# A change to a kernel

A Trainium2 kernel in raw Bass. Each change is traced through the code before it is run; then its result is given, and at the end why.

## The inputs

From the reference program:

~~~python
kernel_name = 'mk_gnn_ffn_d1_gnn_r8_297c6f'
~~~

The reference program's inputs, by name, type and shape:

~~~text
x: float32 [12500, 256]
src: int32 [200000]
dst: int32 [200000]
edge_weight: float32 [200000]
L0_gnn_weight: float32 [256, 256]
L0_gnn_b: float32 [256]
L0_ffn_gamma: float32 [256]
L0_ffn_beta: float32 [256]
L0_ffn_Wr: float32 [256, 8]
L0_ffn_br: float32 [8]
L0_ffn_W1: float32 [8, 256, 512]
L0_ffn_b1: float32 [8, 512]
L0_ffn_W2: float32 [8, 512, 256]
L0_ffn_b2: float32 [8, 256]
~~~

## The kernel

This version passes the check below. Parts that the changes do not touch are left out, as marked.

~~~python
from contextlib import ExitStack
import concourse.bass as bass
from concourse import mybir
F32 = mybir.dt.float32
I32 = mybir.dt.int32
U32 = mybir.dt.uint32
BF16 = mybir.dt.bfloat16
F16 = mybir.dt.float16
ALU = mybir.AluOpType
ACT = mybir.ActivationFunctionType
AX_X = mybir.AxisListType.X
P = 128
NODES, D = 12500, 256
EDGES = 200000
EXPERTS, HID = 8, 512
EPS = 1e-5
NT = -(-NODES // P)
TAIL = NODES - (NT - 1) * P
KD, KH = D // P, HID // P
PER = 16
COLS = NT * PER
# ... lines 22 to 24 left out
BINS = NT + 1
GRP = 4
GRPS = PER // GRP
CHAINS = 2 * GRP
STEPS = -(-((EDGES + NT * (P - 1)) // P) // (2 * PER)) * 2
SLOTT = STEPS * PER
# ... lines 31 to 33 left out
EROWS = 2 * P
NE = (2 * NODES + EXPERTS * (EROWS - 1)) // EROWS
# ... lines 36 to 39 left out
LANES = 7
TURNS = NT // LANES
assert TURNS * LANES == NT and TURNS % 2 == 0
HL = 2 * D
WSCALE = 64.0
HUGE = 3.0e38
def done(steps, name, i):
    return i * len(steps) + steps.index(name) + 1
def rounds(eng, n, body):
    body(0)
    with eng.Fori(1, n - 1) as i:
        body(i)
    body(n - 1)
def is_first(i):
    return isinstance(i, int) and i == 0
def is_last(i, n):
    return isinstance(i, int) and i == n - 1
LN_DVE = ("stats", "aggr", "rstd", "norm")
# ... lines 58 to 67 stand in the diff
    edges_sorted = nc.dram_tensor("edges_sorted", (NSLOT, 4), I32).ap()
    x1_rows = nc.dram_tensor("x1_rows", (NT * P, D), F32).ap()
    xn_rows = nc.dram_tensor("xn_rows", (NT * P, HL), F16).ap()
    expert_in = nc.dram_tensor("expert_in", (NE * EROWS, HL), F16).ap()
    expert_out = nc.dram_tensor("expert_out", (NE * EROWS, D), F32).ap()
    with ExitStack() as ctx:
        def sb(name, shape, dt=F32):
            return ctx.enter_context(nc.sbuf_tensor(name, shape, dt))
        def sem(name):
            return ctx.enter_context(nc.semaphore(name))
        def sem2(name):
            return [sem(f"{name}{i}") for i in range(2)]
        acc = sb("acc", [P, NT, D])
        flat = acc[:, :, :].rearrange("p t d -> p (t d)")
        wsize = EXPERTS * KD * HID // 2
        w1h, w1l = (flat[:, k * wsize:(k + 1) * wsize].bitcast(F16)
                    .rearrange("p (e k n) -> p e k n", e=EXPERTS, k=KD) for k in range(2))
        w2h, w2l = (flat[:, k * wsize:(k + 1) * wsize].bitcast(F16)
                    .rearrange("p (e k n) -> p e k n", e=EXPERTS, k=KH) for k in range(2, 4))
        b2_sb = flat[:, 4 * wsize:4 * wsize + EXPERTS * D].rearrange("p (e n) -> p e n", e=EXPERTS)
        assert 4 * wsize + EXPERTS * D <= NT * D
        csize = 2 * LANES * D
        got1, got2, x1_in, summed = (flat[:, k * csize:(k + 1) * csize]
# ... lines 91 to 97 stand in the diff
        late = recs_f.rearrange("p t w -> p (t w)")
        y_rt, xn_rt, xnT_rt = (late[:, k * LANES * D:(k + 1) * LANES * D].rearrange("p (s n) -> p s n", s=LANES)
                               for k in range(3))
# ... lines 101 to 103 left out
        ex_xT = late[:, 0:4 * EROWS].bitcast(F16).rearrange("p (s n) -> p s n", s=2)
        ex_hh, ex_hl = (late[:, 4 * EROWS * (1 + k):4 * EROWS * (2 + k)].bitcast(F16)
# ... lines 106 to 108 left out
        ramp = sb("ramp", [P, SLOTT])
        past = sb("past", [P, SLOTT], BF16)
        zeros = sb("zeros", [P, ZROWS * D])
        tri = sb("tri", [P, P], BF16)
        rest = sb("rest", [P, P], BF16)
        ones = sb("ones", [P, P], BF16)
        onesf = sb("onesf", [P, P])
        ident = sb("ident", [P, P])
        ident16 = sb("ident16", [P, P], F16)
        valid = sb("valid", [P, 1])
        eps = sb("eps", [P, 1])
        gw_sb = sb("gw_sb", [P, KD, D])
        gb_sb = sb("gb_sb", [P, D])
        gamma_sb = sb("gamma_sb", [P, D])
# ... lines 123 to 130 stand in the diff
        pairs_in = rows_flat[:, 0:2 * LANES * D].bitcast(F16).rearrange("p (b s n) -> p b s n", b=2, s=LANES)
        ex_h = rows_flat[:, 0:8 * EROWS].rearrange("p (s n) -> p s n", s=2)
        ex_y = rows_flat[:, 8 * EROWS:12 * EROWS].rearrange("p (s h n) -> p s h n", s=2, h=2)
        ex_x = rows_flat[:, 12 * EROWS:16 * EROWS].bitcast(F16).rearrange("p (s h n) -> p s h n", s=2, h=2)
        totals, base = (rows_flat[:, k * CHAINS * BINS:(k + 1) * CHAINS * BINS]
                        .rearrange("p (c b) -> p c b", c=CHAINS) for k in range(2))
        binsum = sb("binsum", [P, BINS])
        bintile_i = sb("bintile_i", [P, BINS], I32)
# ... lines 139 to 142 left out
        pos = sb("pos", [P, 2, PER])
# ... lines 144 to 149 left out
        stats = sb("stats", [P, 2, 6])
# ... lines 151 to 153 left out
        normed = sb("normed", [P, 2, D])
        normedT = sb("normedT", [P, 2, D])
        h_out = sb("h_out", [P, 2, D])
        rec_in = sb("rec_in", [P, 2, PER, 4], I32)
        rec_in_f = rec_in[:, :, :, :].bitcast(F32)
        pick = sb("pick", [P, 4, P])
# ... lines 160 to 165 stand in the diff
        picked = sb("picked", [P, NT])
        b1_rows = sb("b1_rows", [EXPERTS * KH, P])
        b1T = sb("b1T", [P, EXPERTS * KH])
# ... lines 169 to 177 left out
        tile_expert = sb("tile_expert", [1, NE], I32)
        dn = sb("dn", [P, NT])
        den = sb("den", [P, NT])
        slot_st = sb("slot_st", [P, 2, LANES, 2], I32)
        bank = [ctx.enter_context(nc.psum_tensor(f"bank{i}", [P, 512], F32)) for i in range(8)]
# ... lines 183 to 189 stand in the diff
        s_hot, s_hist = sem("s_hot"), sem("s_hist")
        s_mid, s_base, s_based, s_colT, s_ends, s_tbl = (sem(n) for n in (
            "s_mid", "s_base", "s_based", "s_colT", "s_ends", "s_tbl"))
        s_rank, s_read, s_count, s_red, s_pos = (sem(n) for n in (
            "s_rank", "s_read", "s_count", "s_red", "s_pos"))
        s_scat = sem2("s_scat")
        s_xin, s_ln_dve, s_ln_act, s_ln_pe, s_hst = (sem2(n) for n in (
            "s_xin", "s_ln_dve", "s_ln_act", "s_ln_pe", "s_hst"))
        s_recin = sem2("s_recin")
        s_row = [sem(f"s_row{k}") for k in range(PER)]
# ... lines 200 to 205 stand in the diff
        s_slots, s_etab = sem("s_slots"), sem("s_etab")
        s_pin, s_st_dve, s_disp = sem2("s_pin"), sem2("s_st_dve"), sem2("s_disp")
# ... lines 208 to 215 stand in the diff
            eng.wait_ge(s, value)
            eng.sem_inc(s_held[which], 1)
        def loads(eng, ap, top):
            return nc.values_load_multi_w_load_instructions(
                ap, engines=(eng.engine,), min_val=0, max_val=top, skip_runtime_bounds_check_because="a table of the program's own")[1]
        x_rows = x
        NP_ = NT // 2
# ... lines 223 to 225 left out
        def _(sp):
            def spread(ap, dst_sb, s):
                full = (P - 1) * COLS
                sp.dma_start(dst_sb[0:P - 1, :], ap[0:full].rearrange("(p t) -> p t", t=COLS)).then_inc(s, 16)
# ... lines 230 to 246 left out
            for k in range(NE * EROWS // (P * ZROWS)):
                sp.dma_start(zgrid[:, k * zn:(k + 1) * zn],
                             zeros[:, :].bitcast(F16)).then_inc(s_zeroed, 16)
            def node_tile(i):
                for sub in range(2):
                    t = 2 * i + sub
                    n = TAIL if is_last(i, NP_) and sub else P
                    if not is_first(i):
                        sp.wait_ge(s_ln_dve[sub], done(LN_DVE, "norm", i - 1))
                    sp.dma_start(xin[0:n, sub, :], x_rows[bass.ds(t * P, n), :]).then_inc(s_xin[sub], 16)
                for sub in range(2):
                    t = 2 * i + sub
                    sp.wait_ge(s_ln_act[sub], done(LN_ACT, "h", i))
                    sp.dma_start(h_rows[bass.ds(t * P, P), :], h_out[:, sub, :]).then_inc(s_hst[sub], 16)
            rounds(sp, NP_, node_tile)
            for sub in range(2):
                sp.wait_ge(s_scat[sub], 16 * PER * NP_)
            def sorted_step(i):
                for sub in range(2):
                    step = 2 * i + sub
                    if not is_first(i):
                        sp.wait_ge(s_sum, PER * (step - 1))
                    sp.dma_start(rec_in[:, sub, :, :],
                                 grid[:, bass.ds(step * PER, PER), :]).then_inc(s_recin[sub], 16)
            rounds(sp, STEPS // 2, sorted_step)
            x1_grid = x1_rows.rearrange("(t p) d -> p t d", p=P)
            xn_grid = xn_rows.rearrange("(t p) d -> p t d", p=P)
            sp.wait_ge(s_acc, SLOTT)
            for k in range(LANES):
# ... lines 276 to 282 stand in the diff
            def dispatch_turns(i):
                for b in range(2):
                    if not is_first(i):
                        sp.wait_ge(s_disp[b], 32 * LANES * i)
                    sp.dma_start(pairs_in[:, b], xn_grid[:, bass.ds(LANES * (2 * i + b), LANES), :])\
                        .then_inc(s_pin[b], 16)
            rounds(sp, TURNS // 2, dispatch_turns)
            for b in range(2):
                sp.wait_ge(s_disp[b], 32 * LANES * (TURNS // 2))
# ... lines 292 to 303 stand in the diff
                        .then_inc(s_exst[sub], 16)
            rounds(sp, NE // 2, expert_step)
            for sub in range(2):
                sp.wait_ge(s_exst[sub], 16 * (NE // 2))
            out_full = out[0:(NT - 1) * P, :].rearrange("(t p) d -> p t d", p=P)
            def combine_turns(i):
                for b in range(2):
                    if not is_first(i):
# ... lines 312 to 314 left out
                for b in range(2):
                    n = LANES - 1 if is_last(i, TURNS // 2) and b else LANES
                    sp.wait_ge(s_cdve[b], 2 * LANES * (i + 1))
                    sp.dma_start(out_full[:, bass.ds(LANES * (2 * i + b), n), :], summed[:, b, 0:n, :])\
                        .then_inc(s_out[b], 16)
            rounds(sp, TURNS // 2, combine_turns)
            sp.dma_start(out[(NT - 1) * P:NODES, :], summed[0:TAIL, 1, LANES - 1, :]).then_inc(s_out[1], 16)
            sp.wait_ge(s_out[0], 16 * (TURNS // 2))
            sp.wait_ge(s_out[1], 16 * (TURNS // 2) + 16)
        @block.gpsimd
# ... lines 325 to 330 stand in the diff
            g.memset(valid[:, :], 1.0).then_inc(s_const, 1)
            pool.wait_ge(s_const, 5)
            g.affine_select(out=tri[:, :], in_=tri[:, :], compare_op=ALU.is_gt, fill=0.0, base=0,
                            pattern=[[1, P]], channel_multiplier=-1).then_inc(s_const, 1)
            g.affine_select(out=rest[:, :], in_=rest[:, :], compare_op=ALU.is_ge, fill=0.0, base=0,
                            pattern=[[-1, P]], channel_multiplier=1).then_inc(s_const, 1)
            g.affine_select(out=ident[:, :], in_=ident[:, :], compare_op=ALU.not_equal, fill=1.0, base=0,
                            pattern=[[-1, P]], channel_multiplier=1).then_inc(s_const, 1)
            g.affine_select(out=valid[:, :], in_=valid[:, :], compare_op=ALU.is_ge, fill=0.0, base=TAIL - 1,
                            pattern=[[0, 1]], channel_multiplier=-1).then_inc(s_const, 1)
# ... lines 341 to 353 left out
            for sub in range(2):
                pool.wait_ge(s_hst[sub], 16 * NP_)
# ... lines 356 to 369 left out
            def dispatch_turns(i):
                for b in range(2):
                    held(pool, "pool", s_pin[b], 16 * (i + 1))
                    held(pool, "pool", s_st_dve[b], i + 1)
                    for k in range(LANES):
                        n = TAIL if is_last(i, TURNS // 2) and b and k == LANES - 1 else P
                        for c in range(2):
                            pool.indirect_dma_start(
# ... lines 378 to 380 left out
                                bounds_check=NE * EROWS - 1, oob_is_err=False).then_inc(s_disp[b], 16)
            rounds(pool, TURNS // 2, dispatch_turns)
            for sub in range(2):
                pool.wait_ge(s_exst[sub], 16 * (NE // 2))
            def fetch_turns(i):
                for b in range(2):
                    held(pool, "pool", s_cidx[b], i + 1)
                    for k in range(LANES):
                        n = TAIL if is_last(i, TURNS // 2) and b and k == LANES - 1 else P
                        for c, got in enumerate((got1, got2)):
                            pool.indirect_dma_start(
                                out=got[0:n, b, k, :], out_offset=None, in_=expert_out[:, :],
                                in_offset=bass.IndirectOffsetOnAxis(ap=slot_st[0:n, b, k, c:c + 1], axis=0),
                                bounds_check=NE * EROWS - 1, oob_is_err=False).then_inc(s_cg[b], 16)
            rounds(pool, TURNS // 2, fetch_turns)
        @block.tensor
        def _(pe):
# ... lines 398 to 414 stand in the diff
            for q in range(4):
# ... lines 416 to 428 stand in the diff
                for k in range(KD):
                    last = nc.tensor.transpose(bank[2 + sub][:, k * P:(k + 1) * P],
                                               normed[:, sub, k * P:(k + 1) * P], ident[:, :])
                last.then_inc(s_ln_pe[sub], 1)
            def ln_h(i, sub):
                pe.wait_ge(s_ln_act[sub], done(LN_ACT, "nT", i))
                for k in range(KD):
                    last = mm(bank[4 + sub][:, 0:D], normedT[:, sub, k * P:(k + 1) * P], gw_sb[:, k, :],
                              start=(k == 0), stop=(k == KD - 1))
                last.then_inc(s_ln_pe[sub], 1)
            pe.wait_ge(s_b1, 16)
            nc.tensor.transpose(bank[7][:, 0:EXPERTS * KH], b1_rows[:, :], ident[0:EXPERTS * KH, 0:EXPERTS * KH])\
                .then_inc(s_b1T, 1)
            pe.wait_ge(s_par, 16 * 6)
# ... lines 443 to 456 stand in the diff
                ln_T(i, 1)
                ln_h(i, 1)
            rounds(pe, NP_, sort_step)
            for sub in range(2):
                pe.wait_ge(s_ln_act[sub], done(LN_ACT, "h", NP_ - 1))
            def sum_step(i):
                for sub in range(2):
                    for k in range(PER):
# ... lines 465 to 472 left out
            def router_turn(i):
                pe.wait_ge(s_rt_dve, done(RT_DVE, "xn", i))
                for k in range(LANES):
                    if not is_first(i):
                        pe.wait_ge(s_rtT_act, LANES * i - LANES + k + 1)
                    for c in range(KD):
                        last = nc.tensor.transpose(bank[k][:, c * P:(c + 1) * P],
                                                   xn_rt[:, k, c * P:(c + 1) * P], ident[:, :])
                    last.then_inc(s_rtT_pe, 1)
                for k in range(LANES):
# ... lines 483 to 487 left out
                    for c in range(KD):
                        last = mm(bank[7][:, 0:EXPERTS], xnT_rt[:, k, c * P:(c + 1) * P], wr_sb[:, c, :],
                                  start=(c == 0), stop=(c == KD - 1))
                    last.then_inc(s_lg_pe, 1)
# ... lines 492 to 498 left out
            for q in range(2):
                last = mm(bank[2 + q][:, 0:half], ones[:, :], ch[:, q * half:(q + 1) * half], start=True, stop=True)
            last.then_inc(s_chp, 1)
            pe.wait_ge(s_ec, 1)
            mm(bank[6][0:EXPERTS, 0:1], eend[0:1, 0:EXPERTS], onesf[0:1, 0:1], start=True, stop=True).then_inc(s_ecs, 1)
            pe.wait_ge(s_etp, 1)
            mm(bank[7][0:1, 0:NE], ones[0:EXPERTS, 0:1], past[0:EXPERTS, 0:NE], start=True, stop=True).then_inc(s_ecs, 1)
            pe.wait_ge(s_wlow, 2 * EXPERTS)
            pe.wait_ge(s_etab, 1)
            def pairs_mm(dst_ap, left, right, first, last_one):
                for n, (a, b) in enumerate(((0, 0), (0, 1), (1, 0))):
# ... lines 510 to 517 stand in the diff
                    for h in range(2):
# ... lines 519 to 528 stand in the diff
                                 for t in (w1h, w1l)]
                            last = pairs_mm(bank[4 * sub + 1 + c // 2][:, c % 2 * EROWS:(c % 2 + 1) * EROWS],
# ... lines 531 to 536 stand in the diff
                        for c in range(KH):
                            at = c * EROWS + h * P
                            w = [t[:, bass.ds(exp[sub], 1), c, :].rearrange("p a n -> p (a n)")
                                 for t in (w2h, w2l)]
                            last = pairs_mm(bank[4 * sub + 3][:, h * D:(h + 1) * D],
                                            [ex_hh[:, sub, at:at + P], ex_hl[:, sub, at:at + P]], w,
                                            c == 0, c == KH - 1)
                    last.then_inc(s_ex_pe[sub], 1)
            rounds(pe, NE // 2, expert_step)
        @block.scalar
        def _(act):
            a = nc.scalar
            act.wait_ge(s_made, 7)
            def std_of(sub, s, wait_sem, value):
                act.wait_ge(wait_sem, value)
                a.activation(std[:, sub, :], mv[:, sub, 1:2], ACT.Sqrt, bias=eps[:, 0:1]).then_inc(s, 1)
            act.wait_ge(s_b1T, 1)
            a.copy(b1T[:, :], bank[7][:, 0:EXPERTS * KH]).then_inc(s_b1c, 1)
            def ln_tile(i):
                def take_T(sub):
                    act.wait_ge(s_ln_pe[sub], done(LN_PE, "nT", i))
                    a.copy(normedT[:, sub, :], bank[2 + sub][:, 0:D]).then_inc(s_ln_act[sub], 1)
                def take_h(sub):
                    if not is_first(i):
                        act.wait_ge(s_hst[sub], 16 * i)
                    act.wait_ge(s_ln_pe[sub], done(LN_PE, "h", i))
                    a.copy(h_out[:, sub, :], bank[4 + sub][:, 0:D]).then_inc(s_ln_act[sub], 1)
                std_of(0, s_ln_act[0], s_ln_dve[0], done(LN_DVE, "aggr", i))
                take_T(0)
                std_of(1, s_ln_act[1], s_ln_dve[1], done(LN_DVE, "aggr", i))
                take_h(0)
                take_T(1)
# ... lines 569 to 577 stand in the diff
                for k in range(LANES):
                    held(act, "act", s_lg_pe, LANES * i + k + 1)
                    a.copy(logits[:, bass.ds(LANES * i + k, 1), :].rearrange("p a e -> p (a e)"),
                           bank[7][:, 0:EXPERTS]).then_inc(s_lg_act, 1)
            rounds(act, TURNS, router_turn)
# ... lines 583 to 594 left out
            for e in range(EXPERTS):
                act.wait_ge(s_win[e % 2], 32 * (e // 2 + 1))
                for n, t in enumerate((w1h, w2h)):
                    a.activation(t[:, e].rearrange("p k n -> p (k n)"), w_in[:, e % 2, n, :], ACT.Copy,
                                 scale=WSCALE).then_inc(s_whigh, 1)
                if e + 2 < EXPERTS:
                    act.wait_ge(s_wlow, 2 * e + 2)
                    load_weights(e + 2)
# ... lines 603 to 613 stand in the diff
                        for c in range(2 * half, 2 * half + 2):
                            last = a.activation(ex_h[:, sub, c * EROWS:(c + 1) * EROWS],
                                                bank[4 * sub + 1 + half][:, c % 2 * EROWS:(c % 2 + 1) * EROWS],
# ... lines 617 to 622 stand in the diff
            v = nc.vector
            link_count = [0]
            def link(ins, s=s_mid):
                link_count[0] += 1
                ins.then_inc(s, 1)
                dve.wait_ge(s, link_count[0])
# ... lines 629 to 631 left out
            v.memset(ones[:, :], 1.0).then_inc(s_made, 1)
            v.memset(onesf[:, :], 1.0).then_inc(s_made, 1)
# ... lines 634 to 636 left out
            v.memset(fill_f[:, :, 1], 2.0 * P)
            v.memset(fill[:, :, 0], FAR).then_inc(s_zero, 1)
            dve.wait_ge(s_const, 1)
# ... lines 640 to 670 stand in the diff
            link(v.tensor_scalar(bintile_i[:, :], bintile_i[:, :], 7, None, ALU.arith_shift_right))
            link(v.tensor_copy(bintile[:, :], bintile_i[:, :]))
            link(v.tensor_tensor_scan(binend[:, :], onesf[:, 0:BINS], bintile[:, :], 0.0, ALU.mult, ALU.add))
            v.sem_inc(s_ends, 1)
            link(v.tensor_tensor(binsum[:, :], binend[:, :], bintile[:, :], ALU.subtract))
            link(v.tensor_scalar(base[:, 0, :], binsum[:, :], float(P), None, ALU.mult))
            for c in range(1, CHAINS):
                link(v.tensor_tensor(base[:, c, :], base[:, c - 1, :], totals[:, c - 1, :], ALU.add))
# ... lines 679 to 682 left out
            v.tensor_scalar(past[0:NT, :], ramp[0:NT, :], endcol[0:NT, 0:1], None, ALU.is_ge).then_inc(s_past, 1)
# ... lines 684 to 690 left out
            def positions(i, sub):
                t = 2 * i + sub
                dve.wait_ge(s_red, GRPS * t + GRPS)
                v.tensor_copy(pos_i[:, sub, :], pos[:, sub, :]).then_inc(s_pos, 1)
                dve.wait_ge(s_pos, done(POS, "int", t))
                v.tensor_scalar(pos_row[:, sub, :], pos_i[:, sub, :], P - 1, None, ALU.bitwise_and).then_inc(s_pos, 1)
                v.tensor_scalar(pos_col[:, sub, :], pos_i[:, sub, :], 7, None, ALU.arith_shift_right).then_inc(s_pos, 1)
                dve.wait_ge(s_pos, done(POS, "col", t))
                if not is_first(i):
                    dve.wait_ge(s_scat[sub], 16 * PER * i)
                v.scalar_tensor_tensor(out=addr[:, sub, :], in0=pos_row[:, sub, :], scalar=float(SLOTT),
                                       in1=pos_col[:, sub, :], op0=ALU.mult, op1=ALU.add).then_inc(s_pos, 1)
                v.tensor_copy(rec_out[:, sub, :, :], recs[:, bass.ds(PER * t, PER), :]).then_inc(s_pos, 1)
            def held_aggr(s, sub, value):
                held(dve, "dve", s, value)
                v.bn_aggr(mv[:, sub, :], stats[:, sub, :]).then_inc(s, 1)
            def sort_step(i):
# ... lines 708 to 735 stand in the diff
                    extract(3)
                    dve.wait_ge(s, done(LN_DVE, "rstd", i))
                    if not is_first(i):
                        dve.wait_ge(s_ln_pe[sub], done(LN_PE, "nT", i - 1))
                    v.tensor_scalar(normed[:, sub, :], xin[:, sub, :], mv[:, sub, 0:1], rstd[:, sub, 0:1],
                                    ALU.subtract, ALU.mult).then_inc(s, 1)
                    positions(i, sub)
            rounds(dve, NP_, sort_step)
            def make_pick(i, sub, k):
# ... lines 745 to 749 left out
                v.tensor_scalar(pick[:, k % 4, :], ramp[:, 0:P], rec_in_f[:, sub, k, 1:2],
                                rec_in_f[:, sub, k, 2:3], ALU.is_equal, ALU.mult).then_inc(s_pick, 1)
            def add_sum(i, sub, k, where):
# ... lines 753 to 757 left out
                v.tensor_tensor(place, place, bank[k % 4][:, 0:D], ALU.add).then_inc(s_acc, 1)
            def sum_step(i):
                for sub in range(2):
                    make_pick(i, sub, 0)
                    make_pick(i, sub, 1)
                    where = loads(dve, tile_bin[0:1, bass.ds(PER * (2 * i + sub), PER)], NT - 1)
                    for k in range(PER):
                        if k + 2 < PER:
                            make_pick(i, sub, k + 2)
                        add_sum(i, sub, k, where[k])
            dve.wait_ge(s_tbl, 8)
# ... lines 769 to 774 stand in the diff
                def lanes(name, one):
                    for k in range(LANES):
                        last = one(k)
# ... lines 778 to 812 stand in the diff
            numbers8 = em8[:, :].unsqueeze(1).broadcast_to([P, NT, EXPERTS])
            link(v.tensor_tensor(logits[:, :, :], logits[:, :, :],
                                 br_sb[:, :].unsqueeze(1).broadcast_to([P, NT, EXPERTS]), ALU.add))
            def largest(values, c, hot_c):
                link(v.tensor_reduce(vals[:, :, c], values, AX_X, ALU.max))
                link(v.tensor_tensor(hot_c, values, over_experts(vals[:, :, c]), ALU.is_equal))
                link(v.tensor_tensor(hot_c, hot_c, numbers8, ALU.mult))
# ... lines 820 to 825 left out
            v.tensor_tensor(dn[:, :], vals[:, :, 1], vals[:, :, 0], ALU.subtract).then_inc(s_exp, 1)
# ... lines 827 to 832 left out
            v.tensor_tensor(gate[:, :, 1], gate[:, :, 0], den[:, :], ALU.mult).then_inc(s_gate, 1)
# ... lines 834 to 873 left out
            for e in range(EXPERTS):
                for n, (high, low) in enumerate(((w1h, w1l), (w2h, w2l))):
                    dve.wait_ge(s_whigh, 2 * e + n + 1)
                    v.scalar_tensor_tensor(out=low[:, e].rearrange("p k n -> p (k n)"), in0=w_in[:, e % 2, n, :],
                                           scalar=WSCALE, in1=high[:, e].rearrange("p k n -> p (k n)"),
                                           op0=ALU.mult, op1=ALU.subtract).then_inc(s_wlow, 1)
# ... lines 880 to 888 left out
            def expert_step(i):
                exp = loads(dve, tile_expert[0:1, bass.ds(2 * i, 2)], EXPERTS - 1)
                for sub in range(2):
                    for half in range(2):
                        part = slice(half * 2 * EROWS, (half + 1) * 2 * EROWS)
                        dve.wait_ge(s_ex_act[sub], done(EX_ACT, ("gelu_a", "gelu_b")[half], i))
                        v.tensor_copy(ex_hh[:, sub, part], ex_h[:, sub, part]).then_inc(s_ex_dve[sub], 1)
                        dve.wait_ge(s_ex_dve[sub], done(EX_DVE, ("high_a", "high_b")[half], i))
                        v.tensor_tensor(ex_hl[:, sub, part], ex_h[:, sub, part], ex_hh[:, sub, part],
                                        ALU.subtract).then_inc(s_ex_dve[sub], 1)
                for sub in range(2):
                    if not is_first(i):
                        dve.wait_ge(s_exst[sub], 16 * i)
                    dve.wait_ge(s_ex_pe[sub], done(EX_PE, "down", i))
                    v.scalar_tensor_tensor(
                        out=ex_y[:, sub], in0=bank[4 * sub + 3][:, :].rearrange("p (h n) -> p h n", h=2),
                        scalar=1.0 / WSCALE, in1=b2_sb[:, bass.ds(exp[sub], 1), :].broadcast_to([P, 2, D]),
                        op0=ALU.mult, op1=ALU.add).then_inc(s_ex_dve[sub], 1)
            rounds(dve, NE // 2, expert_step)
            dve.wait_ge(s_gate, 1)
            for b in range(2):
                dve.wait_ge(s_disp[b], 32 * LANES * (TURNS // 2))
# ... lines 911 to 950 left out
~~~

## The check

Each version is built for the chip and then run in the instruction-level simulator with its race detector on. The run must end, and the outputs must be finite and agree with the reference within bounds. A version can fail by a data race, a semaphore race, a deadlock, NaN or inf, wrong values, a read of memory that it has not written, or a refusal by the build. The simulator fills memory that was never written with NaN and refuses most reads of bytes that still belong to an earlier tile.

## Change 1, to the kernel above

~~~diff
--- before.py
+++ after.py
@@ -58,10 +58,10 @@
 LN_ACT = ("std", "nT", "h")
 LN_PE = ("nT", "h")
 POS = ("int", "row", "col", "addr", "rec")
-RT_DVE = ("stats1", "aggr1", "rstd1", "y", "stats2", "aggr2", "rstd2", "scaled", "xn", "high", "low")
-RT_ACT = ("std1", "std2")
-EX_PE = ("xT", "up_a", "up_b", "down")
-EX_ACT = ("xT", "gelu_a", "gelu_b")
+RT_DVE = ("stats1", "aggr1", "rstd1", "shift1", "stats2", "aggr2", "scaled", "rstd2", "xn")
+RT_ACT = ("std1", "std2", "high")
+EX_PE = ("up_a", "up_b", "down")
+EX_ACT = ("gelu_a", "gelu_b")
 EX_DVE = ("high_a", "low_a", "high_b", "low_b", "y")
 def gnn_moe(nc, x, src, dst, edge_weight, gw, gb, gamma, beta, wr, br, w1, b1, w2, b2, out):
     h_rows = nc.dram_tensor("h_rows", (NT * P, D), F32).ap()
@@ -91,7 +91,7 @@
                                      .rearrange("p (b s n) -> p b s n", b=2, s=LANES) for k in range(4))
         recs = sb("recs", [P, COLS, 4], I32)
         recs_f = recs[:, :, :].bitcast(F32)
-        binf = recs_f[:, :, 3]
+        bins16 = sb("bins16", [P, COLS], BF16)
         src_sb, dst_sb = (flat[:, k * COLS:(k + 1) * COLS].bitcast(I32) for k in range(2))
         ew_sb = flat[:, 2 * COLS:3 * COLS]
         ramp_i = flat[:, 3 * COLS:3 * COLS + SLOTT].bitcast(I32)
@@ -123,8 +123,9 @@
         beta_sb = sb("beta_sb", [P, D])
         wr_sb = sb("wr_sb", [P, KD, EXPERTS])
         br_sb = sb("br_sb", [P, EXPERTS])
-        hot = sb("hot", [P, GRPS, GRP, BINS], BF16)
-        prod = sb("prod", [P, 2, GRP, BINS])
+        hot = sb("hot", [P, 2, BINS, PER], BF16)
+        numbers = sb("numbers", [P, BINS, PER], BF16)
+        prod = sb("prod", [P, 2, BINS, GRP])
         rows = sb("rows", [P, PER, D])
         rows_flat = rows[:, :, :].rearrange("p k d -> p (k d)")
         pairs_out = rows_flat[:, 0:LANES * D].bitcast(F16).rearrange("p (s n) -> p s n", s=LANES)
@@ -160,6 +161,7 @@
         stats_rt = sb("stats_rt", [P, LANES, 6])
         mv_rt = sb("mv_rt", [P, LANES, 2])
         std_rt = sb("std_rt", [P, LANES])
+        shift_rt = sb("shift_rt", [P, LANES])
         rstd_rt = sb("rstd_rt", [P, LANES])
         logits = sb("logits", [P, NT, EXPERTS])
         em8 = sb("em8", [P, EXPERTS])
@@ -183,7 +185,9 @@
         NG = GRP * BINS
         assert NG <= 512
         def counts(b):
-            return bank[b][:, 0:NG].rearrange("p (c b) -> p c b", c=GRP)
+            return bank[b][:, 0:NG].rearrange("p (b c) -> p b c", c=GRP)
+        def hot_of(sub, gidx):
+            return hot[:, sub, :, GRP * gidx:GRP * gidx + GRP]
         s_src, s_edge, s_par = sem("s_src"), sem("s_edge"), sem("s_par")
         s_const, s_made, s_recs = sem("s_const"), sem("s_made"), sem("s_recs")
         s_fill, s_zero, s_zeroed = sem("s_fill"), sem("s_zero"), sem("s_zeroed")
@@ -200,6 +204,7 @@
         s_pick, s_sum, s_acc = sem("s_pick"), sem("s_sum"), sem("s_acc")
         s_rt_dve, s_rt_act, s_rtT_pe, s_rtT_act, s_lg_pe, s_lg_act, s_x1st, s_xnst = (sem(n) for n in (
             "s_rt_dve", "s_rt_act", "s_rtT_pe", "s_rtT_act", "s_lg_pe", "s_lg_act", "s_x1st", "s_xnst"))
+        s_y, s_low = sem("s_y"), sem("s_low")
         s_b1, s_b1T, s_b1c, s_b2 = sem("s_b1"), sem("s_b1T"), sem("s_b1c"), sem("s_b2")
         s_ch, s_chp, s_m2, s_exp, s_ec, s_ecs, s_past, s_etp = (sem(n) for n in (
             "s_ch", "s_chp", "s_m2", "s_exp", "s_ec", "s_ecs", "s_past", "s_etp"))
@@ -208,8 +213,10 @@
         s_win, s_whigh, s_wlow = sem2("s_win"), sem("s_whigh"), sem("s_wlow")
         s_exin, s_ex_pe, s_ex_act, s_ex_dve, s_exst = (
             sem2("s_exin"), sem2("s_ex_pe"), sem2("s_ex_act"), sem2("s_ex_dve"), sem2("s_exst"))
+        s_exT_pe, s_exT_act = sem2("s_exT_pe"), sem2("s_exT_act")
         s_cx, s_cidx, s_cg, s_cdve, s_out = (sem2(n) for n in (
             "s_cx", "s_cidx", "s_cg", "s_cdve", "s_out"))
+        s_numbers = sem("s_numbers")
         s_gate, s_cleared = sem("s_gate"), sem("s_cleared")
         s_held = {n: sem(f"s_held_{n}") for n in ("pool", "act", "dve")}
         def held(eng, which, s, value):
@@ -276,7 +283,7 @@
                 sp.dma_start(x1_grid[:, k * TURNS:(k + 1) * TURNS, :],
                              acc[:, k * TURNS:(k + 1) * TURNS, :]).then_inc(s_x1st, 16)
             def router_turn(i):
-                sp.wait_ge(s_rt_dve, done(RT_DVE, "low", i))
+                sp.wait_ge(s_low, i + 1)
                 sp.dma_start(xn_grid[:, bass.ds(LANES * i, LANES), :], pairs_out).then_inc(s_xnst, 16)
             rounds(sp, TURNS, router_turn)
             sp.wait_ge(s_xnst, 16 * TURNS)
@@ -292,12 +299,15 @@
             sp.wait_ge(s_wlow, 2 * EXPERTS)
             in_grid = expert_in.rearrange("(t p) d -> p t d", p=P)
             out_grid = expert_out.rearrange("(t p) d -> p t d", p=P)
+            def load_rows(i, sub):
+                sp.dma_start(ex_x[:, sub], in_grid[:, bass.ds(2 * (2 * i + sub), 2), :]).then_inc(s_exin[sub], 16)
+            for sub in range(2):
+                load_rows(0, sub)
             def expert_step(i):
-                for sub in range(2):
-                    if not is_first(i):
-                        sp.wait_ge(s_ex_pe[sub], done(EX_PE, "xT", i - 1))
-                    sp.dma_start(ex_x[:, sub], in_grid[:, bass.ds(2 * (2 * i + sub), 2), :])\
-                        .then_inc(s_exin[sub], 16)
+                if not is_last(i, NE // 2):
+                    for sub in range(2):
+                        sp.wait_ge(s_exT_pe[sub], i + 1)
+                        load_rows(i + 1, sub)
                 for sub in range(2):
                     sp.wait_ge(s_ex_dve[sub], done(EX_DVE, "y", i))
                     sp.dma_start(out_grid[:, bass.ds(2 * (2 * i + sub), 2), :], ex_y[:, sub])\
@@ -325,6 +335,8 @@
         def _(pool):
             g = nc.gpsimd
             g.iota(ramp_i, [[1, SLOTT]], base=0, channel_multiplier=0).then_inc(s_const, 1)
+            g.iota(numbers[:, :, :], [[1, BINS], [0, PER]], base=0, channel_multiplier=0,
+                   allow_small_or_imprecise_dtypes=True).then_inc(s_numbers, 1)
             g.memset(tri[:, :], 1.0).then_inc(s_const, 1)
             g.memset(rest[:, :], 1.0).then_inc(s_const, 1)
             g.memset(ident[:, :], 0.0).then_inc(s_const, 1)
@@ -398,17 +410,20 @@
             mm = nc.tensor.matmul
             pe.wait_ge(s_made, 7)
             pe.wait_ge(s_const, 9)
-            def hist_step(t):
-                for gidx in range(GRPS):
-                    pe.wait_ge(s_hot, GRPS * t + gidx + 1)
-                    mm(counts(gidx % 2), ones[:, :], hot[:, gidx, :, :], start=is_first(t) and gidx < 2,
-                       stop=is_last(t, NT) and gidx >= GRPS - 2, skip_group_check=True).then_inc(s_hist, 1)
-            rounds(pe, NT, hist_step)
+            def hist_step(i):
+                for sub in range(2):
+                    pe.wait_ge(s_hot, 2 * i + sub + 1)
+                    for gidx in range(GRPS):
+                        last = mm(counts(gidx % 2), ones[:, :], hot_of(sub, gidx),
+                                  start=is_first(i) and sub == 0 and gidx < 2,
+                                  stop=is_last(i, NP_) and sub == 1 and gidx >= GRPS - 2, skip_group_check=True)
+                    last.then_inc(s_hist, 1)
+            rounds(pe, NP_, hist_step)
             pe.wait_ge(s_ends, 1)
             mm(bank[2][0:NT, 0:1], binend[0:1, 0:NT], onesf[0:1, 0:1], start=True, stop=True).then_inc(s_colT, 1)
             pe.wait_ge(s_base, 1)
             for b in range(2):
-                mm(counts(b), onesf[0:1, :], base[0:1, GRP * b:GRP * b + GRP, :], start=True, stop=False,
+                mm(counts(b), onesf[0:1, :], base[0:1, GRP * b:GRP * b + GRP, :].rearrange("p c b -> p b c"), start=True, stop=False,
                    skip_group_check=True).then_inc(s_based, 1)
             pe.wait_ge(s_past, 1)
             quarter = SLOTT // 4
@@ -416,13 +431,14 @@
                 mm(bank[3 + q][0:1, 0:quarter], ones[0:NT, 0:1], past[0:NT, q * quarter:(q + 1) * quarter],
                    start=True, stop=True).then_inc(s_tbl, 1)
             pe.wait_ge(s_tbl, 8)
-            def rank(t, gidx):
-                pe.wait_ge(s_hot, GRPS * NT + GRPS * t + gidx + 1)
-                mm(counts(gidx % 2), tri[:, :], hot[:, gidx, :, :], start=False, stop=False,
+            def rank(t, sub, gidx):
+                if gidx == 0:
+                    pe.wait_ge(s_hot, t + (NT + 1))
+                mm(counts(gidx % 2), tri[:, :], hot_of(sub, gidx), start=False, stop=False,
                    skip_group_check=True).then_inc(s_rank, 1)
-            def count(t, gidx):
+            def count(t, sub, gidx):
                 pe.wait_ge(s_read, GRPS * t + gidx + 1)
-                mm(counts(gidx % 2), rest[:, :], hot[:, gidx, :, :], start=False, stop=False,
+                mm(counts(gidx % 2), rest[:, :], hot_of(sub, gidx), start=False, stop=False,
                    skip_group_check=True).then_inc(s_count, 1)
             def ln_T(i, sub):
                 pe.wait_ge(s_ln_dve[sub], done(LN_DVE, "norm", i))
@@ -443,14 +459,14 @@
             def sort_step(i):
                 for sub in range(2):
                     t = 2 * i + sub
-                    rank(t, 0)
-                    rank(t, 1)
-                    count(t, 0)
-                    rank(t, 2)
-                    count(t, 1)
-                    rank(t, 3)
-                    count(t, 2)
-                    count(t, 3)
+                    rank(t, sub, 0)
+                    rank(t, sub, 1)
+                    count(t, sub, 0)
+                    rank(t, sub, 2)
+                    count(t, sub, 1)
+                    rank(t, sub, 3)
+                    count(t, sub, 2)
+                    count(t, sub, 3)
                     if sub == 0:
                         ln_T(i, 0)
                 ln_h(i, 0)
@@ -510,8 +526,7 @@
                     ins = mm(dst_ap, left[a], right[b], start=first and n == 0, stop=last_one and n == 2,
                              skip_group_check=True)
                 return ins
-            def expert_step(i):
-                exp = loads(pe, tile_expert[0:1, bass.ds(2 * i, 2)], EXPERTS - 1)
+            def turn_rows(i):
                 for sub in range(2):
                     bT = bank[4 * sub][:, :].bitcast(F16).rearrange("p (q h n) -> p q h n", q=4, h=2)
                     pe.wait_ge(s_exin[sub], 16 * (i + 1))
@@ -519,10 +534,13 @@
                         for q in range(4):
                             last = nc.tensor.transpose(bT[:, q, h, :], ex_x[:, sub, h, q * P:(q + 1) * P],
                                                        ident16[:, :])
-                    last.then_inc(s_ex_pe[sub], 1)
+                    last.then_inc(s_exT_pe[sub], 1)
+            turn_rows(0)
+            def expert_step(i):
+                exp = loads(pe, tile_expert[0:1, bass.ds(2 * i, 2)], EXPERTS - 1)
                 for sub in range(2):
                     xT = ex_xT[:, sub, :].rearrange("p (w k n) -> p w k n", w=2, k=KD)
-                    pe.wait_ge(s_ex_act[sub], done(EX_ACT, "xT", i))
+                    pe.wait_ge(s_exT_act[sub], i + 1)
                     for c in range(KH):
                         for k in range(KD):
                             w = [t[:, bass.ds(exp[sub], 1), k, c * P:(c + 1) * P].rearrange("p a n -> p (a n)")
@@ -531,6 +549,8 @@
                                             w, [xT[:, 0, k, :], xT[:, 1, k, :]], k == 0, k == KD - 1)
                         if c % 2:
                             last.then_inc(s_ex_pe[sub], 1)
+                if not is_last(i, NE // 2):
+                    turn_rows(i + 1)
                 for sub in range(2):
                     pe.wait_ge(s_ex_dve[sub], done(EX_DVE, "low_b", i))
                     for h in range(2):
@@ -569,9 +589,19 @@
                 take_h(1)
             rounds(act, NP_, ln_tile)
             def router_turn(i):
-                for n in range(2):
-                    act.wait_ge(s_rt_dve, done(RT_DVE, f"aggr{n + 1}", i))
+                def std_rt_of(name):
+                    act.wait_ge(s_rt_dve, done(RT_DVE, name, i))
                     a.activation(std_rt[:, :], mv_rt[:, :, 1], ACT.Sqrt, bias=eps[:, 0:1]).then_inc(s_rt_act, 1)
+                std_rt_of("aggr1")
+                held(act, "act", s_rt_dve, done(RT_DVE, "shift1", i))
+                for k in range(LANES):
+                    a.activation(y_rt[:, k, :], acc[:, bass.ds(LANES * i + k, 1), :].rearrange("p a d -> p (a d)"),
+                                 ACT.Identity, bias=shift_rt[:, k:k + 1], scale=rstd_rt[:, k:k + 1]).then_inc(s_y, 1)
+                std_rt_of("aggr2")
+                if not is_first(i):
+                    act.wait_ge(s_xnst, 16 * i)
+                act.wait_ge(s_rt_dve, done(RT_DVE, "xn", i))
+                a.copy(pairs_out[:, :, 0:D], xn_rt).then_inc(s_rt_act, 1)
                 for k in range(LANES):
                     act.wait_ge(s_rtT_pe, LANES * i + k + 1)
                     a.copy(xnT_rt[:, k, :], bank[k][:, 0:D]).then_inc(s_rtT_act, 1)
@@ -603,11 +633,13 @@
             act.wait_ge(s_etab, 1)
             act.wait_ge(s_wlow, 2 * EXPERTS)
             act.wait_ge(s_b1c, 1)
+            def take_xT(i):
+                for sub in range(2):
+                    act.wait_ge(s_exT_pe[sub], i + 1)
+                    a.copy(ex_xT[:, sub, :], bank[4 * sub][:, :].bitcast(F16)).then_inc(s_exT_act[sub], 1)
+            take_xT(0)
             def expert_step(i):
                 exp = loads(act, tile_expert[0:1, bass.ds(2 * i, 2)], EXPERTS - 1)
-                for sub in range(2):
-                    act.wait_ge(s_ex_pe[sub], done(EX_PE, "xT", i))
-                    a.copy(ex_xT[:, sub, :], bank[4 * sub][:, :].bitcast(F16)).then_inc(s_ex_act[sub], 1)
                 for sub in range(2):
                     for half in range(2):
                         held(act, "act", s_ex_pe[sub], done(EX_PE, ("up_a", "up_b")[half], i))
@@ -617,6 +649,8 @@
                                                 ACT.Gelu, bias=b1T[:, bass.ds(exp[sub] * KH + c, 1)],
                                                 scale=1.0 / WSCALE)
                         last.then_inc(s_ex_act[sub], 1)
+                if not is_last(i, NE // 2):
+                    take_xT(i + 1)
             rounds(act, NE // 2, expert_step)
         @block.vector
         def _(dve):
@@ -640,31 +674,32 @@
             link(v.tensor_copy(ramp[:, :], ramp_i))
             dve.wait_ge(s_src, 32)
             link(v.tensor_scalar(ramp_i[:, 0:COLS], src_sb[:, :], 7, None, ALU.arith_shift_right))
-            v.tensor_copy(binf, ramp_i[:, 0:COLS]).then_inc(s_recs, 1)
+            v.tensor_copy(bins16[:, :], ramp_i[:, 0:COLS]).then_inc(s_recs, 1)
             link(v.tensor_scalar(src_sb[:, :], src_sb[:, :], P - 1, None, ALU.bitwise_and))
             v.tensor_copy(recs_f[:, :, 1], src_sb[:, :]).then_inc(s_recs, 1)
             dve.wait_ge(s_edge, 64)
             v.tensor_copy(recs[:, :, 0], dst_sb[:, :]).then_inc(s_recs, 1)
             v.tensor_copy(recs_f[:, :, 2], ew_sb[:, :]).then_inc(s_recs, 1)
-            dve.wait_ge(s_recs, 4)
+            v.memset(recs[:, :, 3], 0).then_inc(s_recs, 1)
+            dve.wait_ge(s_recs, 5)
             link(v.tensor_scalar(em8[:, :], ramp[:, 0:EXPERTS], float(EXPERTS), None, ALU.subtract))
             dve.wait_ge(s_const, 9)
             link(v.tensor_copy(ident16[:, :], ident[:, :]))
             v.sem_inc(s_cleared, 1)
             dve.wait_ge(s_par, 16 * 6)
-            numbers = ramp[:, 0:BINS].unsqueeze(1).broadcast_to([P, GRP, BINS])
-            def one_hot(t, gidx):
-                cols = binf[:, bass.ds(PER * t + GRP * gidx, GRP)].unsqueeze(2).broadcast_to([P, GRP, BINS])
-                v.tensor_tensor(hot[:, gidx, :, :], numbers, cols, ALU.is_equal).then_inc(s_hot, 1)
-            def hist_step(t):
-                for gidx in range(GRPS):
-                    if not is_first(t):
-                        dve.wait_ge(s_hist, GRPS * t - GRPS + gidx + 1)
-                    one_hot(t, gidx)
-            rounds(dve, NT, hist_step)
-            dve.wait_ge(s_hist, GRPS * NT)
+            dve.wait_ge(s_numbers, 1)
+            def one_hot(t, sub):
+                cols = bins16[:, bass.ds(PER * t, PER)].unsqueeze(1).broadcast_to([P, BINS, PER])
+                v.tensor_tensor(hot[:, sub, :, :], numbers[:, :, :], cols, ALU.is_equal).then_inc(s_hot, 1)
+            def hist_step(i):
+                for sub in range(2):
+                    if not is_first(i):
+                        dve.wait_ge(s_hist, 2 * i + sub - 1)
+                    one_hot(2 * i + sub, sub)
+            rounds(dve, NP_, hist_step)
+            dve.wait_ge(s_hist, NT)
             for b in range(2):
-                link(v.tensor_copy(totals[:, GRP * b:GRP * b + GRP, :], counts(b)))
+                link(v.tensor_copy(totals[:, GRP * b:GRP * b + GRP, :], counts(b).rearrange("p b c -> p c b")))
             link(v.tensor_reduce(binsum[:, :], totals[:, :, :].rearrange("p c b -> p b c"), AX_X, ALU.add))
             link(v.tensor_scalar(binsum[:, :], binsum[:, :], float(P - 1), None, ALU.add))
             link(v.tensor_copy(bintile_i[:, :], binsum[:, :]))
@@ -708,28 +743,24 @@
                 for sub in range(2):
                     t = 2 * i + sub
                     s = s_ln_dve[sub]
-                    def hot_one(gidx):
-                        if not is_first(t):
-                            dve.wait_ge(s_count, GRPS * t - GRPS + gidx + 1)
-                        one_hot(t, gidx)
                     def extract(gidx):
                         dve.wait_ge(s_rank, GRPS * t + gidx + 1)
-                        v.tensor_tensor(prod[:, gidx % 2, :, :], hot[:, gidx, :, :], counts(gidx % 2),
+                        v.tensor_tensor(prod[:, gidx % 2, :, :], hot_of(sub, gidx), counts(gidx % 2),
                                         ALU.mult).then_inc(s_read, 1)
                         dve.wait_ge(s_read, GRPS * t + gidx + 1)
-                        v.tensor_reduce(pos[:, sub, GRP * gidx:GRP * gidx + GRP], prod[:, gidx % 2, :, :],
+                        v.tensor_reduce(pos[:, sub, GRP * gidx:GRP * gidx + GRP],
+                                        prod[:, gidx % 2, :, :].rearrange("p b c -> p c b"),
                                         AX_X, ALU.add).then_inc(s_red, 1)
-                    hot_one(0)
-                    hot_one(1)
+                    if not is_first(i):
+                        dve.wait_ge(s_count, GRPS * (t - 1))
+                    one_hot(t, sub)
                     dve.wait_ge(s_xin[sub], 16 * (i + 1))
                     v.bn_stats(stats[:, sub, :], xin[:, sub, :]).then_inc(s, 1)
                     v.tensor_tensor(acc[:, bass.ds(t, 1), :].rearrange("p a d -> p (a d)"), xin[:, sub, :],
                                     gb_sb[:, :], ALU.add)
                     extract(0)
                     held_aggr(s, sub, done(LN_DVE, "stats", i))
-                    hot_one(2)
                     extract(1)
-                    hot_one(3)
                     extract(2)
                     dve.wait_ge(s_ln_act[sub], done(LN_ACT, "std", i))
                     v.reciprocal(rstd[:, sub, :], std[:, sub, :]).then_inc(s, 1)
@@ -769,6 +800,9 @@
             dve.wait_ge(s_cleared, 2)
             rounds(dve, STEPS // 2, sum_step)
             dve.wait_ge(s_acc, SLOTT)
+            def low_parts(i):
+                dve.wait_ge(s_rt_act, done(RT_ACT, "high", i))
+                v.tensor_tensor(pairs_out[:, :, D:HL], xn_rt, pairs_out[:, :, 0:D], ALU.subtract).then_inc(s_low, 1)
             def router_turn(i):
                 def at(name):
                     return done(RT_DVE, name, i)
@@ -778,35 +812,41 @@
                     last.then_inc(s_rt_dve, 1)
                 def x1_of(k):
                     return acc[:, bass.ds(LANES * i + k, 1), :].rearrange("p a d -> p (a d)")
-                def norm_steps(n, source):
-                    lanes(f"stats{n}", lambda k: v.bn_stats(stats_rt[:, k, :], source(k)))
+                def stats_of(n, source):
+                    if n == 2:
+                        def one(k):
+                            dve.wait_ge(s_y, LANES * i + k + 1)
+                            return v.bn_stats(stats_rt[:, k, :], source(k))
+                    else:
+                        def one(k):
+                            return v.bn_stats(stats_rt[:, k, :], source(k))
+                    lanes(f"stats{n}", one)
                     held(dve, "dve", s_rt_dve, at(f"stats{n}"))
                     lanes(f"aggr{n}", lambda k: v.bn_aggr(mv_rt[:, k, :], stats_rt[:, k, :]))
+                    if n == 2:
+                        dve.wait_ge(s_rt_dve, at("aggr2"))
+                def rstd_of(n):
                     dve.wait_ge(s_rt_act, done(RT_ACT, f"std{n}", i))
                     v.reciprocal(rstd_rt[:, :], std_rt[:, :]).then_inc(s_rt_dve, 1)
                     dve.wait_ge(s_rt_dve, at(f"rstd{n}"))
-                norm_steps(1, x1_of)
-                lanes("y", lambda k: v.tensor_scalar(y_rt[:, k, :], x1_of(k), mv_rt[:, k, 0:1],
-                                                     rstd_rt[:, k:k + 1], ALU.subtract, ALU.mult))
-                held(dve, "dve", s_rt_dve, at("y"))
-                norm_steps(2, lambda k: y_rt[:, k, :])
+                stats_of(1, x1_of)
+                if not is_first(i):
+                    low_parts(i - 1)
+                rstd_of(1)
+                v.scalar_tensor_tensor(out=shift_rt[:, :], in0=mv_rt[:, :, 0], scalar=-1.0, in1=rstd_rt[:, :],
+                                       op0=ALU.mult, op1=ALU.mult).then_inc(s_rt_dve, 1)
+                stats_of(2, lambda k: y_rt[:, k, :])
                 lanes("scaled", lambda k: v.scalar_tensor_tensor(
                     out=y_rt[:, k, :], in0=y_rt[:, k, :], scalar=mv_rt[:, k, 0:1], in1=gamma_sb[:, :],
                     op0=ALU.subtract, op1=ALU.mult))
-                dve.wait_ge(s_rt_dve, at("scaled"))
+                rstd_of(2)
                 if not is_first(i):
                     dve.wait_ge(s_rtT_pe, LANES * i)
                 lanes("xn", lambda k: v.scalar_tensor_tensor(
                     out=xn_rt[:, k, :], in0=y_rt[:, k, :], scalar=rstd_rt[:, k:k + 1], in1=beta_sb[:, :],
                     op0=ALU.mult, op1=ALU.add))
-                dve.wait_ge(s_rt_dve, at("xn"))
-                if not is_first(i):
-                    dve.wait_ge(s_xnst, 16 * i)
-                v.tensor_copy(pairs_out[:, :, 0:D], xn_rt).then_inc(s_rt_dve, 1)
-                dve.wait_ge(s_rt_dve, at("high"))
-                v.tensor_tensor(pairs_out[:, :, D:HL], xn_rt, pairs_out[:, :, 0:D],
-                                ALU.subtract).then_inc(s_rt_dve, 1)
             rounds(dve, TURNS, router_turn)
+            low_parts(TURNS - 1)
             def over_experts(ap):
                 return ap.unsqueeze(2).broadcast_to([P, NT, EXPERTS])
             dve.wait_ge(s_lg_act, NT)
~~~

### Trace

1. Hunks in order. Constants: NT = 98, NP_ = 49, BINS = 99, GRPS = 4, TURNS = 14, NG = 396.
- Step tuples: `RT_DVE` has 9 names, `RT_ACT` 3, `EX_PE` 3, `EX_ACT` 2.
- `binf` becomes `bins16` (BF16); `hot` is [P,2,BINS,PER]; new `numbers`, `shift_rt`; `prod` and `counts` transposed; `hot_of` added.
- New semaphores `s_y`, `s_low`, `s_exT_pe`, `s_exT_act`, `s_numbers`.
- SP: the xn store waits `s_low`; `ex_x` loads one trip ahead.
- Pool: bf16 iota into `numbers`.
- PE: hist, rank and count per tile; `turn_rows` one trip ahead (banks 0, 4).
- ACT: writes `y_rt` and the high half of `pairs_out`; `take_xT` one trip ahead.
- DVE: `bins16`, memset of `recs[:,:,3]`, `one_hot` per tile, `low_parts`, router reordered.

2. SBUF growth per partition: `bins16` 1568×2 = 3136 B; `hot` 6336 against 3168, +3168; `numbers` 3168; `shift_rt` 28; `prod` unchanged. About 9.5 KB more. Several allocations are left out, so the total cannot be formed.

3. Values. Bins 0..98 are exact in bf16. `numbers[b,k] = b`, written by Pool and read after `dve.wait_ge(s_numbers, 1)`. `recs[:,:,3]` now has its own writer, the memset, counted in `dve.wait_ge(s_recs, 5)`: bins16, field 1, field 0, field 2, memset make five. The matmul output 99×4 = 396 fp32 fits one bank. The moving operand steps inside a partition only. The Trainium skill does not say whether iota takes a bf16 output; the flag in the call addresses it by name.

4. Histogram. `s_hot` counts one per tile. PE waits 2i+sub+1 = t+1. DVE overwrites `hot[:,sub]` of tile t-2 after `s_hist` ≥ 2i+sub-1 = t-1, which tile t-2's last matmul gives (i=1, sub=0: 1; i=48, sub=1: 96). The increment sits on the last of four matmuls; the Trainium skill, "TensorE: Matmul & The Clock Gate", states matmuls finish in program order. `start` is set at i=0, sub=0, gidx 0 and 1, one per bank. The final wait is NT = 98, equal to the total.

5. Sort. PE waits `s_hot` ≥ t+99: 98 from the histogram plus t+1. DVE overwrites `hot[:,sub]` after `s_count` ≥ 4(t-1), all counts of tile t-2 (t=2: 4; t=97: 384). At i=0 the last readers were hist matmuls, closed by `s_hist` ≥ 98. Do banks 0/1 collide across tiles? `extract(0)` of t waits `s_rank` ≥ 4t+1, behind count(t-1,2) and count(t-1,3) in PE order. rank(t,0) into bank 0 follows `pe.wait_ge(s_read, 4(t-1)+4)`, so the earlier DVE reads are done. rank(t,2) follows count(t,0), which waited for extract(0). DVE reads `hot` in `extract` through the chain one_hot → `s_hot` → rank → `s_rank`. Layout (b, c) agrees in `counts`, `hot_of` and `prod`; `totals` and `base` are (c, b) and are rearranged where they meet `counts`.

6. Router counts. DVE increments `s_rt_dve` as stats1, aggr1, rstd1, shift1, stats2, aggr2, scaled, rstd2, xn, the tuple's order. ACT gives std1, std2, high. No cycle: `low_parts(i-1)` needs high(i-1), which needs only xn(i-1). ACT's `s_xnst` ≥ 16i needs `s_low` ≥ i, given early in DVE turn i. `low_parts(13)` after the loop gives `s_low` = 14.

7. `mv_rt`, `rstd_rt`, `shift_rt`. shift1 reads `mv_rt` after `s_rt_act` std1, itself behind aggr1, and `rstd_rt` after the wait `at("rstd1")`. ACT reads `shift_rt` after `held(... "shift1")`. aggr2 rewrites `mv_rt` after the waits on `s_y`, which follow shift1 and std1. rstd2 rewrites `rstd_rt` after `s_y` ≥ 7i+7 and std2. std2 rewrites `std_rt` behind aggr2, after rstd1 completed. x·rstd − mean·rstd is the old value.

8. `y_rt`. ACT's write in turn i against DVE's xn reads in turn i-1: ACT waited `"xn"` of i-1 earlier in its own stream. The wait `at("scaled")` was removed: is xn's read of `y_rt` still behind scaled's write? `rstd_of(2)` ends with a wait for 9i+8, and all increments come from DVE, scaled's at 9i+7 being included in that count. The in-place scaled write against stats2's reads is closed by `held(... at("stats2"))`, and its scalar by `at("aggr2")`.

9. `xn_rt` and `pairs_out`. xn(i) overwrites `xn_rt`, read by PE (wait `s_rtT_pe` ≥ 7i), by ACT high(i-1) (waited in `low_parts`), and by `low_parts(i-1)` on DVE. That subtract increments only `s_low`, and DVE never waits on `s_low`. Is the overwrite ordered? After the subtract come rstd1 and `dve.wait_ge(s_rt_dve, at("rstd1"))`, a wait on the completion of a later instruction in DVE's strict FIFO queue, and several more such waits before xn. The same question holds for the subtract's write of `pairs_out[:,:,D:HL]` in turn i-1's slot: it follows high(i-1), which followed `s_xnst` ≥ 16(i-1), so the previous store is complete. ACT high(i) overwrites the high half after `s_xnst` ≥ 16i, which chains through SP's `s_low` wait to low_parts(i-1). One store is in flight on `s_xnst` at a time.

10. Expert loads. `load_rows(i+1)` waits `s_exT_pe[sub]` ≥ i+1, the transposes of trip i. PE waits `s_exin` ≥ 16(i+1). Could the next load fill the count early? It issues only after those transposes, so one load per semaphore is in flight. The first loads follow `s_disp` and `s_wlow`, printed above them. `NE // 2` trips give matching totals on `s_exT_pe`, `s_exT_act`, `s_exin`.

11. Bank 4·sub. turn_rows(i+1) writes it after `pe.wait_ge(s_exT_act[sub], i+1)` for both subs, so take_xT(i) has finished reading. take_xT(i+1) waits i+2.

12. `ex_xT`. take_xT(i+1) overwrites what up(i) read; its wait on turn_rows(i+1) lies behind up(i) in PE order, and ACT already held on up_b(i).

13. Up banks and `ex_h`. up(i+1) waits `s_exT_act` ≥ i+2; that copy comes after gelu(i) on ACT, and down(i) earlier waited low_b(i), which is behind gelu_b(i). gelu(i+1) overwrites `ex_h` after up_a(i+1), behind down(i) and hence low_b(i).

14. Bank 4·sub+3. down(i+1) overwrites what y(i) reads on DVE. In the old code the load, waiting in SP behind the y wait, gave a chain; does one remain? down(i+1) waits `done(EX_DVE,"low_b",i+1)` = 5(i+1)+4, which exceeds y(i) = 5i+5 on the same semaphore. `ex_hh` rewritten by high(i+1) follows DVE's waits on down(i) for both subs. No cycle: SP's wait on y(i) comes after it has issued load(i+1), which PE needs before down(i); load(i+1) needs only turn_rows(i) and y(i-1).

15. Weighing. Every count matches and each cross-engine access followed above closes on a printed wait. No fault was followed to a failure. Open: the SBUF total after +9.5 KB, and the bf16 iota. The riskiest new access is xn(i) overwriting `xn_rt` after `low_parts(i-1)` read it, closed by `dve.wait_ge(s_rt_dve, at(f"rstd{n}"))` on a later DVE instruction. The version is expected to pass.

Verdict before the run: it passes the check (chance of passing: 66 in 100).

### Result

The version passed the check.

## Why change 1 passed

A near version read memory that it had not written, or went out of bounds:

~~~text
RuntimeError: Attempt to read data for sbuf tensor recs (id: 7) accessed memory that's partially uninitialized
~~~

From that version to this one:

~~~diff
--- before.py
+++ after.py
@@ -681,5 +681,6 @@
             v.tensor_copy(recs[:, :, 0], dst_sb[:, :]).then_inc(s_recs, 1)
             v.tensor_copy(recs_f[:, :, 2], ew_sb[:, :]).then_inc(s_recs, 1)
-            dve.wait_ge(s_recs, 4)
+            v.memset(recs[:, :, 3], 0).then_inc(s_recs, 1)
+            dve.wait_ge(s_recs, 5)
             link(v.tensor_scalar(em8[:, :], ramp[:, 0:EXPERTS], float(EXPERTS), None, ALU.subtract))
             dve.wait_ge(s_const, 9)
~~~

The easiest place to break was the fourth field of `recs`. In the kernel before the change, `binf = recs_f[:, :, 3]` was that field, and `v.tensor_copy(binf, ramp_i[:, 0:COLS])` was its writer. The change moves the bin numbers to `bins16`, so that copy no longer touches `recs`. The read in `positions` stays four fields wide: `v.tensor_copy(rec_out[:, sub, :, :], recs[:, bass.ds(PER * t, PER), :])`.

The rule comes from the message and the check: most reads that cover bytes nobody wrote are refused, even when the other bytes were written. The near version wrote fields 0, 1 and 2 only and stopped on `recs`, "partially uninitialized". The message names no instruction; the copy into `rec_out` is likely the read, as the first printed read of `recs`.

`v.memset(recs[:, :, 3], 0).then_inc(s_recs, 1)` gives the field a writer. `dve.wait_ge(s_recs, 5)` counts `bins16`, fields 1, 0, 2 and the memset, so all five writes have completed before `one_hot` and `positions` read. The printed readers of `rec_in_f` take fields 1 and 2 only, so stale bytes in field 3 would likely not reach the output on a chip; not run.

The trace in hindsight. The forecast was right. Step 3 decided it: it saw that `recs[:,:,3]` had lost its writer, found the memset and counted five increments on `s_recs`. It did not name the four-field copy into `rec_out` that needs the memset, and step 15 ranked the `xn_rt` overwrite as the riskiest access instead. One clause of step 6 is false: high(i-1) does not need only xn(i-1), since ACT also waits for `s_xnst` ≥ 16(i-1) before that copy. The step's next sentence covers that wait, so its finding of no cycle stands. Step 2 left the SBUF total open because allocations are left out; step 10 took the sole increments of `s_exin` from printed lines only. The result settles, for the build and simulator, the SBUF room, the bf16 iota and the `xn_rt` order of step 9, which rested on a wait for a later DVE instruction; on a chip these are not run.

To carry over. When a value moves out of one field of a record tile into a tile of its own, list the reads that still copy the whole record, and check that the vacated field has a new writer counted in the wait before them.
